# A change to a kernel

A Trainium2 kernel in raw Bass. Each change is traced through the code before it is run; then its result is given, and at the end why.

## The inputs

The reference program's inputs, by name, type and shape:

~~~text
dense_ctx: float32 [1024, 16]
ids: int32 [1024, 39]
tbl_0: float32 [125000, 16]
tbl_1: float32 [1000, 16]
tbl_2: float32 [1250, 16]
tbl_3: float32 [12500, 16]
tbl_4: float32 [1000, 16]
tbl_5: float32 [12500, 16]
tbl_6: float32 [125000, 16]
tbl_7: float32 [1000, 16]
tbl_8: float32 [125000, 16]
tbl_9: float32 [125000, 16]
tbl_10: float32 [12500, 16]
tbl_11: float32 [12500, 16]
tbl_12: float32 [1000, 16]
tbl_13: float32 [125000, 16]
tbl_14: float32 [1250, 16]
tbl_15: float32 [1250, 16]
tbl_16: float32 [12500, 16]
tbl_17: float32 [125000, 16]
tbl_18: float32 [125000, 16]
tbl_19: float32 [1250, 16]
tbl_20: float32 [1000, 16]
tbl_21: float32 [12500, 16]
tbl_22: float32 [125000, 16]
tbl_23: float32 [1250, 16]
tbl_24: float32 [12500, 16]
tbl_25: float32 [125000, 16]
tbl_26: float32 [12500, 16]
tbl_27: float32 [1000, 16]
tbl_28: float32 [1000, 16]
tbl_29: float32 [125000, 16]
tbl_30: float32 [1250, 16]
tbl_31: float32 [12500, 16]
tbl_32: float32 [125000, 16]
tbl_33: float32 [1250, 16]
tbl_34: float32 [1250, 16]
tbl_35: float32 [12500, 16]
tbl_36: float32 [1250, 16]
tbl_37: float32 [1250, 16]
tbl_38: float32 [125000, 16]
W_top1: float32 [272, 512]
b_top1: float32 [512]
W_top2: float32 [512, 256]
b_top2: float32 [256]
W_top3: float32 [256, 1]
L0_rec_W0: float32 [1521, 128]
L0_rec_W1: float32 [2496, 128]
L0_rec_W2: float32 [2496, 128]
L0_rec_b0: float32 [128]
L0_rec_b1: float32 [128]
L0_rec_b2: float32 [128]
~~~

## The kernel

This version passes the check below. Parts that the changes do not touch are left out, as marked.

~~~python
from contextlib import ExitStack
import concourse.bass as bass
from concourse import mybir
F32 = mybir.dt.float32
F32R = mybir.dt.float32r
I32 = mybir.dt.int32
U32 = mybir.dt.uint32
ALU = mybir.AluOpType
ACT = mybir.ActivationFunctionType
AX = mybir.AxisListType
P = 128
B, F, D, L = 1024, 39, 16, 128
H = L // 2
Q = H // 2
NB = B // P
DQ = 4
N = DQ * P
STEPS = B * D // N
PER_B = D // DQ
K = 3
R0 = K * F
T0 = 7
R0_LAST = 2 * F
XR = F + T0 * K - 1
XW = F + T0 * K - 2
NQ = 9
DN = 16
M1, M2 = 512, 256
KINDS = "GPGFFGPGFF" + "FGPGFFGPGF" + "FGFF"
UNITS = len(KINDS)
A_END, C_END = 10, 20
FIRST, LAST = -3, STEPS - 1
NZ, NH, NL = 7, 4, 4
IN_PSUM = range(1, STEPS - 1)
LAST_AT, SPREAD_AT, COPY_AT = 1, 3, 7
LATE_A, LATE_C = (3, 8), (14, 19)
LATE = LATE_C + LATE_A
LATE_FROM = 25
POOL_FROM = 11
def present(r, u):
    if u < A_END:
        return -1 <= r <= STEPS - 2
    if u < C_END:
        return 0 <= r <= STEPS - 1
    return -3 <= r <= STEPS - 4
def kind(r, u):
    if ((r >= LATE_FROM and u in LATE_C) or (r > LATE_FROM and u in LATE_A)):
        return "G"
    k = KINDS[u]
    if k == "P":
        return "P" if r in IN_PSUM else "D"
    return "D" if k == "G" and (r < 0 or (r == 0 and u < POOL_FROM)) else k
def fresh(r):
    return (r + 3) % PER_B == 0
def lag(r):
    return 1 if r < 0 else 2 if r == LAST else 4
ORDER = [(r, u) for r in range(FIRST, LAST + 1) for u in range(UNITS) if present(r, u)]
NUM = {ru: g for g, ru in enumerate(ORDER)}
SPLIT = [ru for ru in ORDER if kind(*ru) != "F"]
SNUM = {ru: n for n, ru in enumerate(SPLIT)}
POOL_LO = {ru: n for n, ru in enumerate(ru for ru in SPLIT if kind(*ru) == "G")}
DVE_LO = {ru: n for n, ru in enumerate(ru for ru in SPLIT if kind(*ru) in "DP")}
HALVES = {ru: n for n, ru in enumerate(ru for ru in SPLIT if kind(*ru) == "P")}
IN_Z = [ru for ru in ORDER if kind(*ru) != "P"]
ZNUM = {ru: n for n, ru in enumerate(IN_Z)}
def z_slot(r, u):
    return ZNUM[r, u] % NZ
def z_before(r, u):
    n = ZNUM[r, u] - NZ
    return IN_Z[n] if n >= 0 else None
def half_lag(r):
    return 1 if r == STEPS - 2 else 2
def behind(r, u, halves):
    for n in (1, 2):
        at = NUM[r, u] - n * halves
        if at >= 0 and ORDER[at] in HALVES and half_lag(ORDER[at][0]) == n:
            return ORDER[at]
    return None
def ring_before(r, u, ring):
    n = SNUM[r, u] - ring
    return SPLIT[n] if n >= 0 else None
def rows0(t):
    return R0 if t < T0 - 1 else R0_LAST
def runs(units):
    found = []
    for u in units:
        if found and (len(found[-1]) == 1 or u - found[-1][-1] == found[-1][-1] - found[-1][-2]):
            found[-1].append(u)
        else:
            found.append([u])
    return found
PAIRED = [u for u in range(UNITS) if u not in (A_END - 1, A_END) and u < C_END]
SPLIT_RUNS = [runs([u for u in PAIRED if (u < A_END) == (w == 0) and KINDS[u] != "F"]) for w in range(2)]
FULL_RUNS = [runs([u for u in PAIRED if (u < A_END) == (w == 0) and KINDS[u] == "F"]) for w in range(2)]
FIRST_FIELDS = 32
BESIDE = [(r, u) for r in (-2, -1) for u in range(UNITS) if present(r, u) for _ in range(2)]
GATHERED = (0, 11, 22, 32, F)
WARM = 7
def cin_tower(nc, dense, ids, tables, w_top1, b_top1, w_top2, b_top2, w_top3, w0, w1, w2, b0, b1, b2, out):
    xT = nc.dram_tensor("xT", [STEPS, XR, N], F32, kind="Internal").ap()
    w0_cols = nc.dram_tensor("w0_cols", [F, XW, L], F32, kind="Internal").ap()
    w0_rows = nc.dram_tensor("w0_rows", [XW, F, L], F32, kind="Internal").ap()
    with ExitStack() as ctx:
        def sb(name, shape, dt=F32):
            return ctx.enter_context(nc.sbuf_tensor(name, shape, dt))
        def sem(name):
            return ctx.enter_context(nc.semaphore(name))
        curY = ctx.enter_context(nc.psum_tensor("curY", [P, N], F32))
        curMM = ctx.enter_context(nc.psum_tensor("curM", [P, 2 * N], F32))
        curM = [curMM[:, 0:N], curMM[:, N:2 * N]]
        h1 = ctx.enter_context(nc.psum_tensor("h1", [P, 2 * N], F32))
        h2 = ctx.enter_context(nc.psum_tensor("h2", [P, 2 * N], F32))
        xk = ctx.enter_context(nc.psum_tensor("xk", [P, N], F32))
        ident = sb("ident", [P, P])
        idx = [sb(f"idx{i}", [P, F], I32) for i in range(2)]
        emb = [sb(f"emb{i}", [P, K * F * D]) for i in range(2)]
        xc = [sb(f"xc{i}", [F, N]) for i in range(2)]
        xs = sb("xs", [P, T0 * N])
        xr = [sb(f"xr{i}", [P, NQ * N]) for i in range(2)]
        xq = [sb(f"xq{i}", [P, 2 * N]) for i in range(2)]
        z = sb("z", [P, NZ, 2 * N])
        zh = sb("zh", [P, NH, 2 * N], F32R)
        zl = sb("zl", [P, NL, 2 * N], F32R)
        direct = [sb(f"direct{i}", [P, N]) for i in range(2)]
        last = sb("last", [P, N])
        zq = sb("zq", [P, 2, P, PER_B])
        zs = sb("zs", [P, 2, B])
        dT = sb("dT", [7 * DN, B])
        bias0 = sb("bias0", [P, 1])
        bias1 = sb("bias1", [P, 1])
        bias2 = sb("bias2", [P, 1])
        bt1 = sb("bt1", [P, M1 // P])
        bt2 = sb("bt2", [P, M2 // P])
        wt3 = sb("wt3", [P, M2 // P])
        nf = KINDS.count("F")
        wf = sb("wf", [P, nf, 2, L])
        wh = sb("wh", [P, UNITS - nf, 2, L], F32R)
        wl = sb("wl", [P, UNITS - nf, 2, L], F32R)
        wh_late = sb("wh_late", [P, len(LATE), 2, L], F32R)
        wl_late = sb("wl_late", [P, len(LATE), 2, L], F32R)
        def full_at(u):
            return KINDS[:u].count("F")
        def split_at(u):
            return u - full_at(u)
        stage0 = xs[:, 0:T0 * L].rearrange("p (t l) -> p t l", l=L)
        stage0r = xs[:, T0 * L:2 * T0 * L].rearrange("p (t l) -> p t l", l=L)
        stage1 = xr[0][:, 0:20 * L].rearrange("p (t l) -> p t l", l=L)
        stage2 = xr[1][:, 0:20 * L].rearrange("p (t l) -> p t l", l=L)
        wrapped = xr[1][0:F, 20 * L:20 * L + XR]
        picks = xr[1][0:R0, 21 * L:21 * L + T0 * R0].rearrange("p (t m) -> p t m", m=R0)
        x0 = xr[1][0:R0, 28 * L:28 * L + N]
        dn = z[:, 0, 0:NB * DN].rearrange("p (j c) -> p j c", c=DN)
        dn7 = z[:, 1, 0:NB * 7 * DN].rearrange("p (j g c) -> p j g c", g=7, c=DN)
        def staged(w, u):
            stage, at = (stage1, 2 * u) if w == 0 else (stage2, 2 * (u - A_END))
            return stage[:, at:at + 2, :]
        def staged_run(w, run):
            at = run[0] - w * A_END
            step = run[1] - run[0] if len(run) > 1 else 1
            pairs = (stage1, stage2)[w].rearrange("p (u a) l -> p u a l", a=2)
            return pairs[:, at:at + step * (len(run) - 1) + 1:step, :, :]
        def rows_of(u, a):
            if u >= C_END:
                return slice(0, rows0(2 * (u - C_END) + a))
            if (u, a) == (A_END - 1, 1):
                return slice(H, P)
            if (u, a) == (A_END, 1):
                return slice(0, H)
            return slice(0, P)
        def tiles_of(u):
            return 1 if u == UNITS - 1 else 2
        SPLIT0 = [u for u in range(C_END, UNITS) if KINDS[u] != "F"]
        HI_OPS = LO_OPS = len(SPLIT_RUNS[0]) + len(SPLIT_RUNS[1]) + len(SPLIT0)
        FULL_OPS = len(FULL_RUNS[0]) + len(FULL_RUNS[1]) + 4 + UNITS - C_END - len(SPLIT0)
        def split_rows(u):
            return R0 if u >= C_END else P
        CA, CB, CC = slice(0, N), slice(N, B - P), slice(B - P, B)
        wAB = xs[:, 0:2 * M1].rearrange("p (k m) -> p k m", m=M1)
        wt2 = xs[:, 2 * M1:2 * M1 + 4 * M2].rearrange("p (k m) -> p k m", m=M2)
        wC = xs[:, 2 * M1 + 4 * M2:2 * M1 + 4 * M2 + P]
        hidA = xr[0][:, 0:4 * N].rearrange("p (k c) -> p k c", k=4)
        hidB = xr[0][:, 4 * N:8 * N].rearrange("p (k c) -> p k c", k=4)
        hid2A = emb[0][:, 0:N], emb[1][:, 0:N]
        hid2B = xr[0][:, 8 * N:9 * N], xq[0][:, 0:N]
        hidC = hidA[:, :, 0:P]
        hid2C = hid2A[0][:, 0:P], hid2A[1][:, 0:P]
        y = xq[0][0:1, N:2 * N]
        ones = sb("ones", [P, 1])
        ident_zeroed = sem("ident_zeroed")
        ident_ready = sem("ident_ready")
        idx_loaded = [sem(f"idx_loaded{i}") for i in range(2)]
        first_idx_loaded = [sem(f"first_idx_loaded{i}") for i in range(2)]
        gathered = [sem(f"gathered{i}") for i in range(2)]
        gathered_first = sem("gathered_first")
        small_loaded = sem("small_loaded")
        w1_loaded = sem("w1_loaded")
        w2_loaded = sem("w2_loaded")
        w0_copied = sem("w0_copied")
        w0_zeroed = sem("w0_zeroed")
        w0_loaded = sem("w0_loaded")
        w0_summed = sem("w0_summed")
        w_hi = sem("w_hi")
        w_lo = sem("w_lo")
        w_full = sem("w_full")
        emb_copied = sem("emb_copied")
        turned = sem("turned")
        xc_copied = sem("xc_copied")
        xT_written = [sem(f"xT_written{i}") for i in range(2)]
        picks_ready = sem("picks_ready")
        picked = sem("picked")
        xs_loaded = [sem(f"xs_loaded{i}") for i in range(4)]
        xr_loaded = [[sem(f"xr_loaded{i}_{k}") for k in range(3)] for i in range(2)]
        xq_loaded = [sem(f"xq_loaded{i}") for i in range(2)]
        z_ready = sem("z_ready")
        z_used = sem("z_used")
        z_second = sem("z_second")
        hi_second = sem("hi_second")
        lo_first = sem("lo_first")
        hi_ready = sem("hi_ready")
        lo_dve = sem("lo_dve")
        lo_pool = sem("lo_pool")
        read0 = sem("read0")
        read1 = sem("read1")
        read2 = sem("read2")
        sumA = sem("sumA")
        sumB = sem("sumB")
        allA = sem("allA")
        allB = sem("allB")
        top_loaded = sem("top_loaded")
        dense_loaded = sem("dense_loaded")
        dense_spread = sem("dense_spread")
        dense_turned = sem("dense_turned")
        dense_copied = sem("dense_copied")
        top_done = sem("top_done")
        top_read = sem("top_read")
        ones_ready = sem("ones_ready")
        top_weighted = sem("top_weighted")
        top_sum = sem("top_sum")
        end_done = sem("end_done")
        end_read = sem("end_read")
        out_written = sem("out_written")
        block = ctx.enter_context(nc.Block())
        def bank(r, layer):
            if r < 0:
                return curY if layer == 0 and r != -2 else curM[r == -2]
            return xk[:, :] if (r, layer) == (STEPS - 3, 2) else curM[(r + (layer - 1) % 3) % 2]
        def l0_bank(s):
            return bank(s - 3, 0)
        def xk_bank(s):
            return {1: h2[:, 0:N], 2: h2[:, N:2 * N]}.get(s, xk[:, :])
        def pick_banks(p):
            return (h1, curMM)[p % 2]
        TOP_BANKS = h1[:, 0:N], h1[:, N:2 * N], curY[:, :], xk[:, :], curM[1]
        def top_bank(i):
            return TOP_BANKS[i % 4 if i < 8 else 4 if i in (8, 13) else i - 9]
        def end_bank(i):
            return (h1[:, 0:N], h1[:, N:2 * N], curY[:, :], xk[:, :])[i]
        def top_cols(i):
            second = 4 <= i < 8 or 10 <= i < 12 or i == 13
            return (CB, B - P - N) if second else (CA, N)
        @block.gpsimd
        def _(pool):
            def load_ids(b, slot):
                pool.dma_start(idx[slot][:, :], ids[bass.ds(b * P, P), :]).then_inc(idx_loaded[slot], 16)
            def gather(f, slot, done):
                nc.gpsimd.indirect_dma_start(
                    out=emb[slot][:, f * D:(f + 1) * D], out_offset=None, in_=tables[f],
                    in_offset=bass.IndirectOffsetOnAxis(ap=idx[slot][:, f:f + 1].bitcast(U32), axis=0),
                ).then_inc(done, 16)
            def subtract(r, u):
                n = split_rows(u)
                before = ring_before(r, u, NL)
                if before is not None:
                    pool.wait_ge(z_used, NUM[before] + 1)
                pool.wait_ge(hi_ready, SNUM[r, u] + 1)
                nc.gpsimd.tensor_tensor(zl[0:n, SNUM[r, u] % NL, :], z[0:n, z_slot(r, u), :],
                                        zh[0:n, SNUM[r, u] % NH, :], ALU.subtract).then_inc(lo_pool, 1)
            def weight_lo_late(n):
                pool.wait_ge(w_hi, HI_OPS + n + 1)
                nc.gpsimd.tensor_tensor(wl_late[:, n, :, :], wf[:, full_at(LATE[n]), :, :], wh_late[:, n, :, :],
                                        ALU.subtract).then_inc(w_lo, 1)
            def round_(r):
# ... lines 283 to 291 left out
                if gathers and r > 0 and part == 0:
                    pool.wait_ge(turned, 4 * (b - 1))
                    pool.nop(nofuse=True)
                spread = [u for u in range(UNITS) if present(r, u)]
                over = 15 if part == 3 else len(spread) - 2
                f = 0
# ... lines 298 to 329 left out
        def _(sp):
            def write_x(t, slot, x=None):
                x = xc[slot] if x is None else x
                to = xT[bass.ds(t, 1), :, :].rearrange("o f c -> (o f) c")
                sp.dma_start(to[0:F, :], x[0:F, :]).then_inc(xT_written[slot], 16)
                sp.dma_start(to[F:XR, :], x[0:XR - F, :]).then_inc(xT_written[slot], 16)
            def load_xs(t, p):
                for k in (0, 2, 1) if p < 3 else (0, 1):
                    nt = 2 if p < 3 else 1
                    src = bass.AP(xT.tensor, (t * XR + k + 2 * p * K) * N, [[N, F], [K * N, nt], [1, N]])
                    sp.dma_start(xs[k * F:(k + 1) * F, 2 * p * N:(2 * p + nt) * N].rearrange("p (t c) -> p t c", c=N),
                                 src).then_inc(xs_loaded[p], 16)
            def load_xr(t, slot, k):
                for a in (0, 2, 1, 3):
                    src = bass.AP(xT.tensor, (t * XR + 12 * k + a) * N, [[0, Q], [4 * N, 3], [1, N]])
                    sp.dma_start(xr[slot][a * Q:(a + 1) * Q, 3 * k * N:3 * (k + 1) * N].rearrange("p (q c) -> p q c", c=N),
                                 src).then_inc(xr_loaded[slot][k], 16)
            def load_xq(t, slot):
                for a in range(2):
                    src = bass.AP(xT.tensor, (t * XR + 4 * NQ + a) * N, [[0, H], [(2 - a) * N, 2], [1, N]])
                    sp.dma_start(xq[slot][a * H:(a + 1) * H, :].rearrange("p (q c) -> p q c", c=N),
                                 src).then_inc(xq_loaded[slot], 16)
            def round_(r):
                t = r + 3
                if t < STEPS:
# ... lines 355 to 359 left out
                    for p in range(4):
                        sp.wait_ge(z_ready, NUM[r - 1, C_END + p] + 1)
                        sp.nop(nofuse=True)
                        load_xs(t, p)
# ... lines 364 to 427 left out
            for p in range(4):
                sp.wait_ge(z_ready, NUM[-2, C_END + p] + 1)
                load_xs(2, p)
            sp.wait_ge(picked, 4)
# ... lines 432 to 435 left out
            for r in range(1, LAST + 1):
                if r == STEPS - 3:
                    sp.wait_ge(z_ready, NUM[STEPS - 4, UNITS - 1] + 1)
                    sp.dma_start(wAB, w_top1[0:2 * P, :].rearrange("(k p) m -> p k m", p=P)).then_inc(top_loaded, 16)
                    sp.dma_start(wt2, w_top2.rearrange("(k p) m -> p k m", p=P)).then_inc(top_loaded, 16)
# ... lines 441 to 452 left out
        def _(dve):
            def weight_full(w, run):
                n = len(run)
                nc.vector.tensor_copy(wf[:, full_at(run[0]):full_at(run[0]) + n, :, :],
                                      staged_run(w, run)).then_inc(w_full, 1)
            def weight_lo(w, run):
                n, at = len(run), split_at(run[0])
                nc.vector.tensor_tensor(wl[:, at:at + n, :, :], staged_run(w, run), wh[:, at:at + n, :, :],
                                        ALU.subtract).then_inc(w_lo, 1)
# ... lines 462 to 477 left out
            dve.wait_ge(w0_zeroed, 1)
            for u in sorted(range(C_END, UNITS), key=lambda u: KINDS[u] == "F"):
                n, t, nt = rows0(2 * (u - C_END)), 2 * (u - C_END), tiles_of(u)
                to = wf[0:n, full_at(u), 0:nt, :] if KINDS[u] == "F" else stage0[0:n, t:t + nt, :]
                nc.vector.tensor_tensor(to, stage0[0:n, t:t + nt, :], stage0r[0:n, t:t + nt, :],
                                        ALU.add).then_inc(w_full if KINDS[u] == "F" else w0_summed, 1)
            for u in range(C_END, UNITS):
                if KINDS[u] != "F":
                    done += 1
                    dve.wait_ge(w_hi, done)
                    nc.vector.tensor_tensor(wl[0:R0, split_at(u), :, :], stage0[0:R0, 2 * (u - C_END):2 * (u - C_END) + 2, :],
                                            wh[0:R0, split_at(u), :, :], ALU.subtract).then_inc(w_lo, 1)
            dve.wait_ge(ident_ready, 1)
# ... lines 491 to 499 left out
            def z_free(r, u):
                before = z_before(r, u)
                if before is not None and kind(*before) == "G":
                    dve.wait_ge(lo_pool, POOL_LO[before] + 1)
                if before is not None and kind(*before) == "D":
                    dve.wait_ge(lo_dve, DVE_LO[before] + 1)
                if before is not None and kind(*before) == "F":
                    dve.wait_ge(z_used, NUM[before] + 1)
            def pair(x, h, slot):
                return nc.vector.tensor_tensor(z[:, slot, :].rearrange("p (a n) -> p a n", a=2), x, h, ALU.mult)
# ... lines 510 to 523 left out
            def product2(r, u):
                s = r
                if u == A_END:
                    dve.wait_ge(read1, 7 * (s + 1))
                z_free(r, u)
                if u == A_END:
                    pair(xq[s % 2][:, :].rearrange("p (a n) -> p a n", a=2),
                         h2[:, 0:N].unsqueeze(1).to_broadcast([P, 2, N]), z_slot(r, u)).then_inc(z_ready, 1)
                else:
                    q = u - A_END - 1
                    x = xr[s % 2][:, q * N:(q + 1) * N].unsqueeze(1).to_broadcast([P, 2, N])
                    pair(x, h2[:, :].rearrange("p (a n) -> p a n", a=2), z_slot(r, u)).then_inc(z_ready, 1)
            def product0(r, u):
                s = r + 3
                if u == C_END:
                    dve.wait_ge(turned, s + 1)
                p = u - C_END
                each = 48 if p < 3 else 32
                t = 2 * (u - C_END)
                n, nt = rows0(t), tiles_of(u)
                if s == 0:
# ... lines 545 to 559 left out
            def product_half(r, u, a):
                done = z_ready if a == 0 else z_second
                if a == 0 and HALVES[r, u] > 0:
                    dve.wait_ge(lo_dve, DVE_LO[r, u])
                if a == 1:
                    dve.wait_ge(lo_first, HALVES[r, u] + 1)
                s, q, h = (r + 1, u, h1) if u < A_END else (r, u - A_END - 1, h2)
                if u < A_END and u % 3 == 0:
                    dve.wait_ge(xr_loaded[s % 2][u // 3], 64 * (s // 2 + 1))
                nc.vector.tensor_tensor(curY[:, :], xr[s % 2][:, q * N:(q + 1) * N], h[:, a * N:(a + 1) * N],
                                        ALU.mult).then_inc(done, 1)
            def subtract_half(r, u, a):
                before = ring_before(r, u, NL)
                if before is not None:
                    dve.wait_ge(z_used, NUM[before] + 1)
                if a == 0:
                    dve.wait_ge(hi_ready, SNUM[r, u] + 1)
                else:
                    dve.wait_ge(hi_second, HALVES[r, u] + 1)
                cols = slice(a * N, (a + 1) * N)
                nc.vector.tensor_tensor(zl[:, SNUM[r, u] % NL, cols], curY[:, :], zh[:, SNUM[r, u] % NH, cols],
                                        ALU.subtract).then_inc(lo_dve if a == 1 else lo_first, 1)
            def subtract(r, u):
                n = split_rows(u)
                before = ring_before(r, u, NL)
                if before is not None:
                    dve.wait_ge(z_used, NUM[before] + 1)
                dve.wait_ge(hi_ready, SNUM[r, u] + 1)
                nc.vector.tensor_tensor(zl[0:n, SNUM[r, u] % NL, :], z[0:n, z_slot(r, u), :],
                                        zh[0:n, SNUM[r, u] % NH, :], ALU.subtract).then_inc(lo_dve, 1)
            def sum_d(src, w, s, done, whole, b):
                nc.vector.tensor_reduce(zq[:, w, :, s % PER_B], src[:, :].rearrange("p (b d) -> p b d", d=DQ),
                                        AX.X, ALU.add).then_inc(done, 1)
                if s % PER_B == PER_B - 1:
                    dve.wait_ge(done, s + 1)
                    nc.vector.tensor_reduce(zs[:, w, bass.ds(b * P, P)], zq[:, w, :, :], AX.X, ALU.add).then_inc(whole, 1)
            def sum_direct(s):
                dve.wait_ge(read0, 7 * (s + 1))
                dve.wait_ge(read1, 7 * (s + 1))
                if s >= PER_B and s % PER_B == 0:
                    dve.wait_ge(allA, s // PER_B)
                sum_d(direct[s % 2], 0, s, sumA, allA, s // PER_B)
            def sum_last(s):
                dve.wait_ge(read2, s + 1)
                if s >= PER_B and s % PER_B == 0:
                    dve.wait_ge(allB, s // PER_B)
                sum_d(last, 1, s, sumB, allB, s // PER_B)
            def weigh_top(g):
                (first, second), n = (hid2B, B - P - N) if g else (hid2A, N)
                dve.wait_ge(top_read, 12 if g else 10)
                nc.vector.tensor_scalar(first[:, 0:n], first[:, 0:n], wt3[:, 0:1], None, ALU.mult).then_inc(top_weighted, 1)
                dve.wait_ge(top_weighted, g + 1)
                nc.vector.scalar_tensor_tensor(first[:, 0:n], second[:, 0:n], wt3[:, 1:2], first[:, 0:n],
                                               ALU.mult, ALU.add).then_inc(top_sum, 1)
            def round_(r):
                for u in range(UNITS):
                    if not present(r, u):
                        continue
                    second, finished = behind(r, u, 1), behind(r, u, 2)
                    if finished:
                        subtract_half(*finished, 1)
                    if second:
                        subtract_half(*second, 0)
                        product_half(*second, 1)
                    if kind(r, u) == "P":
                        product_half(r, u, 0)
                    elif u < A_END:
                        product1(r, u)
                    elif u < C_END:
                        product2(r, u)
                    else:
                        product0(r, u)
                    if u == 3 and r >= 0:
                        sum_direct(r)
                    if u == 13 and r >= 1:
                        sum_last(r - 1)
                    if u == A_END + NZ - 1 and r == LAST:
                        weigh_top(0)
                        weigh_top(1)
                    for back in (1, 2, 4):
                        lo = ORDER[NUM[r, u] - back] if NUM[r, u] >= back else None
                        if lo is not None and lag(lo[0]) == back and kind(*lo) == "D":
                            subtract(*lo)
            for r in range(FIRST, 1):
                round_(r)
            for r in range(1, LAST):
                round_(r)
            sum_direct(LAST)
            round_(LAST)
            sum_last(LAST)
        @block.scalar
        def _(act):
            for w, loaded in enumerate((w1_loaded, w2_loaded)):
                act.wait_ge(loaded, 16 * 10)
                for run in SPLIT_RUNS[w]:
                    n, at = len(run), split_at(run[0])
                    nc.scalar.activation(wh[:, at:at + n, :, :], staged_run(w, run), ACT.Copy).then_inc(w_hi, 1)
            for n, u in enumerate(SPLIT0):
                act.wait_ge(w0_summed, n + 1)
                nc.scalar.activation(wh[0:R0, split_at(u), :, :], stage0[0:R0, 2 * (u - C_END):2 * (u - C_END) + 2, :],
                                     ACT.Copy).then_inc(w_hi, 1)
            act.wait_ge(dense_loaded, 16)
            nc.scalar.activation(dn7, dn.unsqueeze(2).to_broadcast([P, NB, 7, DN]), ACT.Copy).then_inc(dense_spread, 1)
            act.wait_ge(dense_turned, 1)
            nc.scalar.activation(dT[:, 0:N], curY[0:7 * DN, :], ACT.Copy).then_inc(dense_copied, 1)
            nc.scalar.activation(dT[:, N:B], curM[1][0:7 * DN, :], ACT.Copy).then_inc(dense_copied, 1)
            def hi_half(r, u, a):
                if a == 0:
                    act.wait_ge(z_ready, NUM[r, u] + 1)
                else:
                    act.wait_ge(z_second, HALVES[r, u] + 1)
                before = ring_before(r, u, NH)
                if before is not None:
                    act.wait_ge(z_used, NUM[before] + 1)
                nc.scalar.activation(zh[:, SNUM[r, u] % NH, a * N:(a + 1) * N], curY[:, :],
                                     ACT.Copy).then_inc(hi_ready if a == 0 else hi_second, 1)
            def hi(r, u):
                second = behind(r, u, 1)
                if second:
                    hi_half(*second, 1)
                if kind(r, u) == "P":
                    hi_half(r, u, 0)
                elif kind(r, u) != "F":
                    n = split_rows(u)
                    act.wait_ge(z_ready, NUM[r, u] + 1)
                    before = ring_before(r, u, NH)
                    if before is not None:
                        act.wait_ge(z_used, NUM[before] + 1)
                    nc.scalar.activation(zh[0:n, SNUM[r, u] % NH, :], z[0:n, z_slot(r, u), :],
                                         ACT.Copy).then_inc(hi_ready, 1)
            def copy_first_emb():
                act.wait_ge(gathered_first, 16 * FIRST_FIELDS)
                cut = FIRST_FIELDS * D
                to = emb[0][:, F * D:].rearrange("p (k c) -> p k c", k=K - 1)
                nc.scalar.activation(to[:, :, 0:cut], emb[0][:, 0:cut].unsqueeze(1).to_broadcast([P, K - 1, cut]), ACT.Copy)
                act.wait_ge(gathered[0], 16 * (F - FIRST_FIELDS))
                nc.scalar.activation(to[:, :, cut:], emb[0][:, cut:F * D].unsqueeze(1).to_broadcast([P, K - 1, F * D - cut]),
                                     ACT.Copy).then_inc(emb_copied, 1)
            def copy_emb(b):
                act.wait_ge(gathered[b % 2], 16 * F * (b // 2 + 1) - 16 * FIRST_FIELDS * (b % 2 == 0))
                nc.scalar.activation(emb[b % 2][:, F * D:].rearrange("p (k c) -> p k c", k=K - 1),
                                     emb[b % 2][:, 0:F * D].unsqueeze(1).to_broadcast([P, K - 1, F * D]),
                                     ACT.Copy).then_inc(emb_copied, 1)
            def copy_x0():
                act.wait_ge(w_lo, LO_OPS)
                act.wait_ge(w_full, FULL_OPS)
                act.wait_ge(turned, 1)
                nc.scalar.activation(x0.rearrange("p (b d) -> p b d", d=DQ),
                                     xk[0:R0, :].rearrange("p (d b) -> p b d", d=DQ), ACT.Copy).then_inc(xc_copied, 1)
            def copy_xc(t):
                act.wait_ge(turned, t + 1)
                if t >= 3:
                    act.wait_ge(xT_written[t % 2], 32 * (t // 2))
                nc.scalar.activation(xc[t % 2][:, :].rearrange("p (b d) -> p b d", d=DQ),
                                     xk_bank(t)[0:F, :].rearrange("p (d b) -> p b d", d=DQ), ACT.Copy).then_inc(xc_copied, 1)
            def relu(dst, src, bias, done):
                nc.scalar.activation(dst, src, ACT.Relu, bias=bias).then_inc(done, 1)
            DIRECT = 6
            DIRECT_FIRST = (DIRECT, 0, 1, 2, 3, 4, 5)
            def take(i, h, cur, bias, done, to):
                if i < 2:
                    relu(h[i * H:(i + 1) * H, 0:N], cur[0:H, :], bias[0:H, :], done)
                elif i < 6:
                    p, f = (i - 2) * Q, (i - 1) % 2 * Q
                    relu(h[p:p + Q, N:2 * N], cur[f:f + Q, :], bias[f:f + Q, :], done)
                else:
                    relu(to, cur[H:P, :], bias[H:P, :], done)
            def take0(r, i):
                s = r + 2
                if i == DIRECT:
                    act.wait_ge(z_used, NUM[r - 1, UNITS - 1] + 1)
                    if s >= 2:
                        act.wait_ge(sumA, s - 1)
                if i == 0 and r >= -1:
                    act.wait_ge(z_ready, NUM[r, A_END - 1] + 1)
                take(i, h1, l0_bank(s), bias0, read0, direct[s % 2][0:H, :])
            def take1(r, i):
                s = r + 1
                if i == DIRECT:
                    act.wait_ge(z_used, NUM[r, A_END - 1] + 1)
                    if s >= 2:
                        act.wait_ge(sumA, s - 1)
                if i == 0:
                    act.wait_ge(z_ready, NUM[r, C_END - 1 if r >= 0 else UNITS - 1] + 1)
                take(i, h2, bank(r, 1), bias1, read1, direct[s % 2][H:P, :])
            def weight_hi_late(n):
                nc.scalar.activation(wh_late[:, n, :, :], wf[:, full_at(LATE[n]), :, :], ACT.Copy).then_inc(w_hi, 1)
            def take2(s):
                act.wait_ge(z_used, NUM[s, C_END - 1] + 1)
                if s >= 1:
                    act.wait_ge(sumB, s)
                relu(last[:, :], bank(s, 2), bias2[:, :], read2)
            def round_(r):
                for u in range(UNITS):
                    if present(r, u):
                        hi(r, u)
                    if r == -2 and u == UNITS - 1:
                        for i in DIRECT_FIRST:
                            take0(r, i)
                    if r == LATE_FROM and 2 <= u < 2 + len(LATE):
                        weight_hi_late(u - 2)
                    if u == SPREAD_AT and r >= 1 and fresh(r) and r <= STEPS - 4:
                        copy_emb((r + 3) // PER_B)
                    if u == LAST_AT and r >= 1:
                        take2(r - 1)
                    if u == COPY_AT and 0 <= r <= STEPS - 4:
                        copy_xc(r + 3)
                    if u == A_END - 1 and r == -1:
                        for i in DIRECT_FIRST:
                            take0(r, i)
                    if 0 <= r <= STEPS - 3:
                        for i in {8: [DIRECT], A_END: [0, 1, 2], A_END + 1: [3, 4], A_END + 2: [5]}.get(u, []):
                            take0(r, i)
                    if 0 <= r <= STEPS - 4:
                        for i in {C_END - 2: [DIRECT], C_END: [0, 1, 2, 3], C_END + 1: [4, 5]}.get(u, []):
                            take1(r, i)
                    if u == UNITS - 1 and (r == -1 or STEPS - 4 < r <= STEPS - 2):
                        for i in DIRECT_FIRST:
                            take1(r, i)
            copy_first_emb()
            copy_x0()
            for t in range(1, 3):
                copy_xc(t)
            act.wait_ge(small_loaded, 16 * 6)
            for r in range(FIRST, 1):
                round_(r)
            for r in range(1, LAST):
                round_(r)
            take2(LAST - 1)
            def read_top(i):
                act.wait_ge(top_done, i + 1)
                cur, cols, n = top_bank(i), *top_cols(i)
                if i < 8:
                    hid = hidB if i >= 4 else hidA
                    relu(hid[:, i % 4, 0:n], cur[:, 0:n], bt1[:, i % 4:i % 4 + 1], top_read)
                elif i < 12:
                    hid = hid2B if i >= 10 else hid2A
                    relu(hid[i % 2][:, 0:n], cur[:, 0:n], bt2[:, i % 2:i % 2 + 1], top_read)
                else:
                    to = y if i == 12 else direct[0][0:1, 0:n]
                    nc.scalar.activation(to, cur[0:1, 0:n], ACT.Copy).then_inc(top_read, 1)
            units = [u for u in range(UNITS) if present(LAST, u) and kind(LAST, u) != "F"]
            early = [u for u in units if u - A_END < NZ][:NH]
            for i in range(13):
                read_top(i)
                for u in {3: early[0:2], 8: early[2:3], 10: early[3:4]}.get(i, ()):
                    hi(LAST, u)
            for u in units[len(early):]:
                hi(LAST, u)
            take2(LAST)
            act.wait_ge(sumA, STEPS - 1)
            read_top(13)
            for m in range(4):
                act.wait_ge(end_done, m + 1)
                relu(hidC[:, m, :], end_bank(m)[:, 0:P], bt1[:, m:m + 1], end_read)
            for m in range(2):
                act.wait_ge(end_done, 4 + m + 1)
                relu(hid2C[m], end_bank(m)[:, P:2 * P], bt2[:, m:m + 1], end_read)
            act.wait_ge(end_done, 7)
            nc.scalar.activation(direct[0][0:1, N - P:N], end_bank(2)[0:1, P:2 * P], ACT.Copy).then_inc(end_read, 1)
        @block.tensor
        def _(pe):
            def turn(t, b):
                ev = emb[b % 2][:, :].rearrange("p (f d) -> p d f", d=D)
                for c in range(DQ):
                    mm = nc.tensor.transpose(xk_bank(t)[0:R0, c * P:(c + 1) * P], ev[:, DQ * (t % PER_B) + c, :],
                                             ident[:, :])
                mm.then_inc(turned, 1)
            def contract(r, u, cur, start, stop):
                n = tiles_of(u)
                if kind(r, u) == "F":
                    pe.wait_ge(z_ready, NUM[r, u] + 1)
                    order = (1, 0) if u == A_END else range(n)
                    for i, a in enumerate(order):
                        rows = rows_of(u, a)
                        mm = nc.tensor.matmul(cur[:, :], wf[rows, full_at(u), a, :],
                                              z[rows, z_slot(r, u), a * N:(a + 1) * N],
                                              start=start and i == 0, stop=stop and i == n - 1)
                else:
                    h, l, w = SNUM[r, u] % NH, SNUM[r, u] % NL, split_at(u)
                    w_low, w_high = wl, wh
                    if KINDS[u] == "F":
                        w, w_low, w_high = LATE.index(u), wl_late, wh_late
                        if r <= LATE_FROM + 1:
                            pe.wait_ge(w_hi, HI_OPS + w + 1)
                            pe.wait_ge(w_lo, LO_OPS + w + 1)
                    pe.wait_ge(hi_ready, SNUM[r, u] + 1)
                    for a in range(n):
                        if kind(r, u) == "P" and a == 1:
                            pe.wait_ge(hi_second, HALVES[r, u] + 1)
                        rows = rows_of(u, a)
                        cols = slice(a * N, (a + 1) * N)
                        nc.tensor.matmul(cur[:, :], w_low[rows, w, a, :], zh[rows, h, cols], start=start and a == 0, stop=False)
                        nc.tensor.matmul(cur[:, :], w_high[rows, w, a, :], zh[rows, h, cols], start=False, stop=False)
                    if kind(r, u) == "G":
                        pe.wait_ge(lo_pool, POOL_LO[r, u] + 1)
                    else:
                        pe.wait_ge(lo_dve, DVE_LO[r, u] + 1)
                    for a in range(n):
                        rows = rows_of(u, a)
                        mm = nc.tensor.matmul(cur[:, :], w_high[rows, w, a, :], zl[rows, l, a * N:(a + 1) * N],
                                              start=False, stop=stop and a == n - 1)
                mm.then_inc(z_used, 1)
            def round_(r):
                for u in range(UNITS):
                    if not present(r, u):
                        continue
                    if u < A_END:
                        if u == 0 and 0 <= r <= STEPS - 4:
                            t = r + 3
                            pe.wait_ge(emb_copied, t // PER_B + 1)
                            pe.wait_ge(z_ready, NUM[r - 1, UNITS - 1] + 1)
                            pe.wait_ge(xc_copied, t)
                            turn(t, t // PER_B)
                        if u == 0 and r == 0:
                            pe.wait_ge(read1, 7)
                        if u == 0 and 1 <= r <= STEPS - 3:
                            pe.wait_ge(read2, r)
                        if u == 0 and r == STEPS - 2:
                            pe.wait_ge(read0, 7 * STEPS)
                        contract(r, u, bank(r, 1), u == 0, u == A_END - 1)
                    elif u < C_END:
                        if u == A_END and r == 0:
                            pe.wait_ge(read0, 7 * 2)
                        if u == A_END and 1 <= r < STEPS - 3:
                            pe.wait_ge(read0, 7 * (r + 3))
                        if u == A_END and r == STEPS - 3:
                            pe.wait_ge(z_ready, NUM[r - 1, UNITS - 1] + 1)
                            pe.wait_ge(xc_copied, STEPS)
                        if u == A_END and r > STEPS - 3:
                            pe.wait_ge(read1, 7 * (r + 1))
                        contract(r, u, bank(r, 2), u == A_END, u == C_END - 1)
                    else:
                        if u == C_END and r == -1:
                            pe.wait_ge(read0, 7)
                        if u == C_END and r >= 0:
                            pe.wait_ge(read1, 7 * (r + 2))
                        contract(r, u, l0_bank(r + 3), u == C_END, u == UNITS - 1)
            pe.wait_ge(ident_ready, 1)
            pe.wait_ge(dense_spread, 1)
            for c in range(NB):
                to = curY if c < DQ else curM[1]
                mm = nc.tensor.transpose(to[0:7 * DN, c % DQ * P:(c % DQ + 1) * P],
                                         dn7[:, c, :, :].rearrange("p g c -> p (g c)"), ident[:, :])
            mm.then_inc(dense_turned, 1)
            pe.wait_ge(gathered_first, 16 * FIRST_FIELDS)
            for c in range(WARM):
                nc.tensor.matmul(h1[:, c % 2 * N:(c % 2 + 1) * N], ident[:, :], emb[0][:, 0:N], start=True, stop=True)
            def pick(p):
                for a in range(2 if p < 3 else 1):
                    n = rows0(2 * p + a)
                    mm = nc.tensor.matmul(pick_banks(p)[0:n, a * N:(a + 1) * N], picks[:, 2 * p + a, 0:n], x0,
                                          start=True, stop=True)
                mm.then_inc(picked, 1)
            pe.wait_ge(emb_copied, 1)
            turn(0, 0)
            turn(1, 0)
            pe.wait_ge(picks_ready, 3 + T0 * K)
            pe.wait_ge(dense_copied, 2)
            pe.wait_ge(xc_copied, 1)
            pick(0)
            pick(1)
            turn(2, 0)
            for p in range(2, 4):
                pe.wait_ge(z_ready, NUM[-3, C_END + p - 2] + 1)
                pick(p)
            pe.wait_ge(w_hi, HI_OPS)
            pe.wait_ge(w_lo, LO_OPS)
            pe.wait_ge(w_full, FULL_OPS)
            for r in range(FIRST, 1):
                round_(r)
            for r in range(1, LAST):
                round_(r)
            pe.wait_ge(top_loaded, 16 * 6)
            pe.wait_ge(read2, STEPS - 2)
            pe.wait_ge(read0, 7 * STEPS)
            pe.wait_ge(z_ready, NUM[LAST - 1, A_END - 1] + 1)
            pe.wait_ge(xc_copied, STEPS)
            pe.wait_ge(allA, NB - 1)
            pe.wait_ge(allB, NB - 1)
            pe.wait_ge(read1, 7 * STEPS)
            def dense_part(i, first):
                cols, n = top_cols(i)
                m = slice(i % 4 * Q, i % 4 * Q + DN)
                return nc.tensor.matmul(top_bank(i)[:, 0:n], wC[m, :], dT[m, cols], start=first, stop=not first)
            def sums_part(i, first):
                cols, n = top_cols(i)
                mc = slice(i % 4 * P, (i % 4 + 1) * P)
                for k in range(2):
                    mm = nc.tensor.matmul(top_bank(i)[:, 0:n], wAB[:, k, mc], zs[:, k, cols], start=first and k == 0,
                                          stop=not first and k == 1)
                return mm
            def layer2(i):
                _, n = top_cols(i)
                hid = hidB if i >= 10 else hidA
                for k in range(4):
                    mm = nc.tensor.matmul(top_bank(i)[:, 0:n], wt2[:, k, i % 2 * P:(i % 2 + 1) * P], hid[:, k, 0:n],
                                          start=k == 0, stop=k == 3)
                mm.then_inc(top_done, 1)
            def layer3(i):
                _, n = top_cols(i)
                pe.wait_ge(ones_ready, 1)
                pe.wait_ge(top_sum, i - 11)
                nc.tensor.matmul(top_bank(i)[0:1, 0:n], ones[:, :], (hid2A, hid2B)[i - 12][0][:, 0:n],
                                 start=True, stop=True).then_inc(top_done, 1)
            for i in range(4):
                dense_part(i, True)
            for i in range(4):
                sums_part(i, False).then_inc(top_done, 1)
            for i in range(4, 8):
                pe.wait_ge(top_read, i - 3)
                sums_part(i, True)
            for i in range(4, 8):
                dense_part(i, False).then_inc(top_done, 1)
            pe.wait_ge(read2, STEPS - 1)
            layer2(8)
            pe.wait_ge(top_read, 5)
# ... lines 977 to 1006 left out
_TBL = [f"tbl_{f}" for f in range(F)]
_INS = (["dense_ctx", "ids"] + _TBL + ["W_top1", "b_top1", "W_top2", "b_top2", "W_top3"]
        + ["L0_rec_W0", "L0_rec_W1", "L0_rec_W2", "L0_rec_b0", "L0_rec_b1", "L0_rec_b2"])
def kernel(**inputs):
# ... lines 1011 to 1016 left out
    for name in _INS:
        a = _np.ascontiguousarray(inputs[name])
        arrays[f"in_{name}_dram"] = a
        aps[name] = nc.dram_tensor(f"in_{name}_dram", a.shape, _mybir.dt.from_np(a.dtype), kind="ExternalInput").ap()
    out = nc.dram_tensor("out_0_dram", (B, 1), F32, kind="ExternalOutput").ap()
# ... lines 1022 to 1026 left out
~~~

## The check

Each version is built for the chip and then run in the instruction-level simulator with its race detector on. The run must end, and the outputs must be finite and agree with the reference within bounds. A version can fail by a data race, a semaphore race, a deadlock, NaN or inf, wrong values, a read of memory that it has not written, or a refusal by the build. The simulator fills memory that was never written with NaN and refuses most reads of bytes that still belong to an earlier tile.

## Change 1, to the kernel above

~~~diff
--- before.py
+++ after.py
@@ -35,6 +35,7 @@
 LAST_AT, SPREAD_AT, COPY_AT = 1, 3, 7
 LATE_A, LATE_C = (3, 8), (14, 19)
 LATE = LATE_C + LATE_A
+SHORT, LONGER = (STEPS - 3, STEPS - 2), (8, 19)
 LATE_FROM = 25
 POOL_FROM = 11
 def present(r, u):
@@ -44,6 +45,8 @@
         return 0 <= r <= STEPS - 1
     return -3 <= r <= STEPS - 4
 def kind(r, u):
+    if r in SHORT and u in LONGER:
+        return "F"
     if ((r >= LATE_FROM and u in LATE_C) or (r > LATE_FROM and u in LATE_A)):
         return "G"
     k = KINDS[u]
@@ -773,7 +776,9 @@
                     if 0 <= r <= STEPS - 4:
                         for i in {C_END - 2: [DIRECT], C_END: [0, 1, 2, 3], C_END + 1: [4, 5]}.get(u, []):
                             take1(r, i)
-                    if u == UNITS - 1 and (r == -1 or STEPS - 4 < r <= STEPS - 2):
+                    if r == STEPS - 2 and u < 7:
+                        take1(r - 1, DIRECT_FIRST[u])
+                    if u == UNITS - 1 and r in (-1, STEPS - 2):
                         for i in DIRECT_FIRST:
                             take1(r, i)
             copy_first_emb()
~~~

### Trace

1. The diff, hunk by hunk.
 - `SHORT, LONGER = (STEPS - 3, STEPS - 2), (8, 19)`: two new constants. STEPS = 1024·16/512 = 32, so SHORT = (29, 30).
 - `kind`: (29,8), (29,19), (30,8) and (30,19) turn from "G" to "F". This touches SPLIT, SNUM, POOL_LO, the zh/zl rings, the `lo_pool` and `hi_ready` counts, and the weights used.
 - Scalar `round_`: `take1(29, ·)` moves from the end of round 29 to one call per unit at u = 0..6 of round 30. The end-of-round call stays for r = -1 and 30. It touches h2, direct[0], bank curM[1] and `read1`.

2. Kind change, operands. `contract` for "F" reads `wf[rows, full_at(u), a, :]` and z. KINDS[8] and KINDS[19] are "F", so wf holds both units, written by `weight_full` before PE passes `pe.wait_ge(w_full, FULL_OPS)`. In the printed lines nothing rewrites wf later. Both operands are F32, as for every other F unit. The operands are sound.

3. Kind change, slots. IN_Z keeps every kind but "P", so ZNUM and `z_slot` do not move. When slot reuse meets (29,8) as `before`, `z_free` takes its F branch: `dve.wait_ge(z_used, NUM[before] + 1)`. PE reads z for F and increments `z_used` after its matmul, so that read is covered. `hi` issues nothing for F.

4. Kind change, rings. SNUM loses four entries, and hi, both subtracts and `contract` all index by the same SNUM; `contract` counts its `lo_pool` and `lo_dve` waits by POOL_LO and DVE_LO. `ring_before` waits on `z_used` of the entry four splits back, which still precedes. Pool's `round_` is partly left out, so whether it calls subtract only for kind "G" is not visible.

5. Does the moved take1 still meet its own waits? `DIRECT_FIRST` = (6,0,1,2,3,4,5). At u=0, take1(29,6) waits `z_used` NUM[29,9]+1 and `sumA` ≥ 29 (s = 30). sum_direct(28) ran in DVE's round 28, so both can come. At u=1, take1(29,0) waits `z_ready` NUM[29,19]+1, the last product of round 29 to read the old h2. That is satisfiable, and it guards h2 against overwriting.

6. Does the bank stay safe? bank(29,1) = curM[29%2] = curM[1]. The next writer of curM[1] is contract(30,10), bank(30,2) = curM[(30+1)%2]. It waits `read1` ≥ 7·31 = 217. The take1 rounds -1..29 number 31, so 217 means take1(29) complete. contract(30,0) writes curM[0] and waits `read0` ≥ 224, which take0(29) provides in round 29. No collision follows.

7. Who else waits on `read1` = 217? product2(30,10) does, later. So does `sum_direct`: DVE's round_ has `if u == 3 and r >= 0: sum_direct(r)`, and sum_direct(30) opens with `dve.wait_ge(read0, 7 * (s + 1))` and `dve.wait_ge(read1, 7 * (s + 1))`, the latter 217. So in round 30 DVE, after the product of unit 3, stops until all seven take1(29) calls have run.

8. Can ACT deliver all seven by then? Before round 30 `read1` is 210. Each iteration runs `hi(30,u)` first, then the take.
 - u=0: G, z_ready of (30,0); take gives 211.
 - u=1: P, first half, then take2(29); take gives 212.
 - u=2: hi_half(30,1,1) since half_lag(30)=1, then G; 213.
 - u=3: G (late A); 214.
 - u=4: kind F, and `behind(30,4,1)` is None, since neither (30,3) nor (30,2) is in HALVES, so no wait; 215.
 - u=5: KINDS[5] is "G", so `act.wait_ge(z_ready, NUM[r, u] + 1)` waits for the product of (30,5).
 
 The takes at u=5 and u=6 come after that wait.

9. Where does DVE issue (30,5)? In its own order, after u=3's sum_direct(30) and u=4. DVE is held at `read1` ≥ 217 while it reads 215; ACT is held at z_ready of (30,5). The skill's engine page gives ACT and DVE as strict FIFO, so neither can step past its wait. No other printed line increments `read1`. PE and Pool can drain units up to (30,3) but release neither wait. The cycle does not depend on timing.

10. In the old order, take1(29) ended round 29 on ACT, ahead of any hi of round 30, so 217 arrived without DVE's round 30. Moving it past unit 3 closed the loop.

11. Weighing: steps 2 to 6 show no earlier race or stale read; the unseen Pool lines remain open. The ACT/DVE cycle of steps 8 and 9 is certain on every schedule, in round 30. The forecast is a deadlock.

Verdict before the run: it deadlocks (chance of passing: 3 in 100).

### Result

The version deadlocked.

~~~text
DeadlockException: Deadlock detected!
simulate(): machine quiescent with 44 timeline(s) still parked — deadlock:
  core 0 I-14062: parked on SemWait { wait: SyncWait { sync_type: semaphore, id: 138, ant_name: Some("z_ready"), wait_mode: sem_ge_imm, wait_value: Some(743), wait_reg: None }, receive_overhead_ns: 29 }
  core 0 I-193
~~~

## Trying a fix

Step 9 found this: DVE holds at `read1` 217 in `sum_direct(30)`. The printed 743 is `NUM[30,4] + 1`, PE's wait for unit 4's product; ACT's wait for unit 5 would be 744. The message is cut there. The sum must follow unit 6; at `A_END`, `product2` already waits for 217.

~~~diff
--- before.py
+++ after.py
@@ -633,5 +633,5 @@
                     else:
                         product0(r, u)
-                    if u == 3 and r >= 0:
+                    if u == (A_END if r == STEPS - 2 else 3) and r >= 0:
                         sum_direct(r)
                     if u == 13 and r >= 1:
~~~

DVE now issues the products of units 3 to 9 before it needs 217, so ACT can pass units 5 and 6 and finish the seven takes. `direct[0]` is next rewritten only after `sumA` reaches 31, and round 30's last takes need only 30, so the later sum keeps its data and counts. The risk left is a left-out line relying on the old place, or the kind change in Pool's unseen round; both look small. Chance of passing: 88 in 100.

The patched version passed the check.

The patched version passed in the simulator and was not run on a chip. It cures the fault and keeps every line of the change; `sum_direct(30)` gives up its place before unit 4's product. `product2(30, 10)` already waited for 217, so no new wait stands before unit 11. "The sum must follow unit 6" holds only while the takes stay: issuing all seven on ACT before `hi(30, 5)` would also break the cycle. Reading 743 as PE's wait is likely, since left-out SP lines may also wait on `z_ready`.

## Why change 1 failed

The rule comes from the code: a wait must not be fed by an instruction queued behind one that needs work the waiter issues later. The Trainium skill's TensorE page gives ACT and DVE as strict FIFO. Before the change, all seven `take1(29, ·)` calls stood in ACT's queue ahead of every `hi` of round 30, so 217 needed no product of that round.

On a chip the same waits would hang.

The trace in hindsight. The forecast was right, and steps 8 and 9 decided it. Step 9's "drain units up to (30,3)" agrees with a wait for the product of (30,4) being parked.

Step 3 is false in "`hi` issues nothing for F": `hi(29, 8)` still issues `hi_half(29, 6, 1)` and `hi(29, 19)` issues `hi_half(29, 17, 1)` through `behind`. This has no bearing on the deadlock.

Step 4 left Pool's `round_` open because its lines are left out. The patched version keeps the `kind` change and passes, which settles that doubt for the simulator. No second fault showed.

To carry over. When reads on one engine are moved later and interleaved with its other waits, find every wait on their semaphore, and check that the last read which such a wait counts precedes, in its own queue, any wait on work that the waiting engine issues afterwards.
